# A change to a kernel

A Trainium2 kernel in raw Bass. Each change is traced through the code before it is run; then its result is given, and at the end why.

## The inputs

From the reference program:

~~~python
kernel_name = 'mk_flamingo_gated_d1_seqx_r4_92a3e9'
~~~

The reference program's inputs, by name, type and shape:

~~~text
x: float32 [16, 128, 1024]
ctx_4096: float32 [16, 128, 1024]
g_xattn: float32 [1]
g_ffn: float32 [1]
L0_xattn_Wq: float32 [128, 128]
L0_xattn_bq: float32 [128]
L0_xattn_Wk: float32 [128, 128]
L0_xattn_bk: float32 [128]
L0_xattn_Wv: float32 [128, 128]
L0_xattn_bv: float32 [128]
L0_xattn_Wo: float32 [128, 128]
L0_xattn_bo: float32 [128]
L0_ffn_gate_w: int32 [1024, 3584]
L0_ffn_gate_z: int32 [8, 3584]
L0_ffn_gate_s: float32 [8, 3584]
L0_ffn_up_w: int32 [1024, 3584]
L0_ffn_up_z: int32 [8, 3584]
L0_ffn_up_s: float32 [8, 3584]
L0_ffn_down_w: int32 [3584, 1024]
L0_ffn_down_z: int32 [28, 1024]
L0_ffn_down_s: float32 [28, 1024]
~~~

## The kernel

This version passes the check below. Parts that the changes do not touch are left out, as marked.

~~~python
import concourse.bass as bass
from concourse import mybir
from contextlib import ExitStack
def flamingo_layer(nc, x_in, ctx_in, g_xattn, g_ffn, WqT, bq, WkT, bk, WvT, bv, WoT, bo,
                   gate_w, gate_z, gate_s, up_w, up_z, up_s, down_w, down_z, down_s, out):
    fp32, fp16, bf16, i32 = mybir.dt.float32, mybir.dt.float16, mybir.dt.bfloat16, mybir.dt.int32
    ALU, ACT, AX = mybir.AluOpType, mybir.ActivationFunctionType, mybir.AxisListType
    P = 128
    B, C, T = x_in.shape
    HEADS, WIN = 8, 16
    HD = C // HEADS
    PAD = WIN // 2
    QB = 32
    KW = QB + WIN
    NJ = T // QB
    HG = 4
    GC = HG * HD
    S = 4
    JQ = NJ // S
# ... lines 20 to 33 stand in the diff
    NC = F // (P * SC)
    ROWS = B * C
    TB = 1024
    NT = ROWS // TB
    TT = TB // P
# ... lines 39 to 43 left out
    NCT = T // P
# ... lines 45 to 47 left out
    KH = NK // 2
# ... lines 49 to 52 left out
    with ctx:
        def sb(name, shape, dt, stack=ctx):
            return stack.enter_context(nc.sbuf_tensor(name, shape, dt))
        def sem(name):
            return ctx.enter_context(nc.semaphore(name))
# ... lines 58 to 62 left out
        scale = sb("scale", [P, 2, SC, 3, NK], fp32)
        def as_rows(b, n=1):
# ... lines 65 to 80 stand in the diff
        pr = sb("pr", [P, 2, 2, JQ, KW], fp32, att)
        rmax = sb("rmax", [P, 2, 2, JQ], fp32, att)
        wq = sb("wq", [P, C], fp32, att)
        wk = sb("wk", [P, C], fp32, att)
        wv = sb("wv", [P, C], fp32, att)
# ... lines 86 to 92 stand in the diff
        xr = sb("xr", [P, T], fp32, att)
        xn = sb("xn", [P, T], fp32, att)
        oT = xn
        on = as_rows(B - 1).rearrange("p (n c) -> p n c", c=C)
# ... lines 97 to 99 left out
        stats = sb("stats", [P, 2, 2, 6], fp32, att)
        mv = sb("mv", [P, 2, 2], fp32, att)
        var_eps = sb("var_eps", [P, 2], fp32, att)
# ... lines 103 to 116 stand in the diff
        w_int = sb("w_int", [P, 2, SC, 2, NK, P], fp16)
        d_int = sb("d_int", [P, 2, SC, T], fp16)
# ... lines 119 to 123 left out
        row_dram = nc.dram_tensor("rows_after_attention", (B, P, T), fp32, kind="Internal").ap()
        pair = [ctx.enter_context(nc.psum_tensor(f"bank{n}", [P, 2, HALF], fp32)) for n in range(4)]
        bank = [pair[n // 2][:, n % 2, :] for n in range(8)]
# ... lines 127 to 133 stand in the diff
        zeroed, consts_made, masks_made, gates_ready = (
# ... lines 135 to 141 stand in the diff
        stats_done, mv_done, shift_done, x_normed = (
            sem("stats_done"), sem("mv_done"), sem("shift_done"), sem("x_normed"))
        stats2_done, mv2_done, shift2_done, row_normed = (
            sem("stats2_done"), sem("mv2_done"), sem("shift2_done"), sem("row_normed"))
        residual_set = sem("residual_set")
        projected, high_taken, emptied_proj = sem("projected"), sem("high_taken"), sem("emptied_proj")
# ... lines 148 to 154 stand in the diff
        unit_ready, acc_started, summed, silu_ready, hid_ready, h_hi_ready, h_lo_ready = (
            sem("unit_ready"), sem("acc_started"), sem("summed"), sem("silu_ready"), sem("hid_ready"),
            sem("h_hi_ready"), sem("h_lo_ready"))
        down_ready, d_summed, d_scaled, d_added = (
            sem("down_ready"), sem("d_summed"), sem("d_scaled"), sem("d_added"))
        row_back = [sem(f"rows_of_block{t}_back") for t in range(NT)]
# ... lines 161 to 172 stand in the diff
        tasks = first_tasks + [t for b in range(B) for s in range(S) for part in tasks_of(b, s) for t in part]
        tasks += end_tasks
# ... lines 175 to 185 stand in the diff
        for u, kind, b in ((LAST_X, "x", B - 2), (LAST_O, "o", B - 1), (LAST_TURN, "x", B - 1)):
            last_at[u] = [(kind, b, 0), (kind, b, 1)]
        last_pair = {t: u % 4 for u, some in last_at.items() for t in some}
# ... lines 189 to 243 left out
        def _(sp):
# ... lines 245 to 249 left out
                    sp.wait_ge(x_normed, b - 1)
                sp.dma_start(rows[b % 4][:, :], x_in[b]).then_inc(x_loaded[b % 2], 16)
# ... lines 252 to 261 stand in the diff
                    sp.wait_ge(scores_ready, S * (b - 1))
                for h in range(HG):
                    for hg in range(2):
# ... lines 265 to 281 stand in the diff
                    for d in (0, KW):
# ... lines 283 to 289 stand in the diff
            load_x(1)
            for n, v in enumerate((bq, bk, bo)):
                sp.dma_start(bias[:, n:n + 1], v.rearrange("(p a) -> p a", a=1)).then_inc(bias_loaded, 16)
            for m, v in enumerate((gate_s, up_s)):
                sp.dma_start(gu_stage[m * NK:(m + 1) * NK, 0:F], v).then_inc(s_loaded, 16)
# ... lines 295 to 301 stand in the diff
                slot = n % 2
                if not first:
                    sp.wait_ge(w_cast, c * NPC + n - 1)
                if n < NGU:
                    ww, zz = ((gate_w, gate_z), (up_w, up_z))[n % 2]
                    col, k = (c * SC + n // 4) * P, n // 2 % 2 * KH
                    src = ww[k * P:(k + KH) * P, bass.ds(col, P)].rearrange("(k p) i -> p k i", p=P)
                    zrc = zz[k:k + KH, bass.ds(col, P)].partition_broadcast(P)
                else:
                    r, col = c * SC + (n - NGU) // 2, n % 2 * KH * P
                    src = down_w[bass.ds(r * P, P), col:col + KH * P].rearrange("p (k i) -> p k i", k=KH)
                    zrc = down_z[bass.ds(r, 1), col:col + KH * P].rearrange("a (k i) -> (a k) i", k=KH)\
                        .partition_broadcast(P)
                sp.dma_start(raw_w[:, slot], src).then_inc(raw_loaded[slot], 16)
                sp.dma_start(raw_z[:, slot], zrc).then_inc(raw_loaded[slot], 16)
# ... lines 317 to 325 stand in the diff
            for b in range(B):
                if b == B - 1:
# ... lines 328 to 359 left out
        def _(pool):
            nc.gpsimd.memset(minus_half[:, :], -0.5).then_inc(consts_made, 1)
# ... lines 362 to 369 stand in the diff
                pool.wait_ge(moments_ready, b + 1)
                if b:
# ... lines 372 to 387 left out
            def split_p(b, s):
# ... lines 389 to 392 left out
                src = pr[:, buf].rearrange("p g x k -> p (g x) k")
                hi, lo = halves_of_p(buf)
# ... lines 395 to 400 stand in the diff
                nc.gpsimd.tensor_tensor(raw_z[:, slot], raw_w[:, slot], raw_z[:, slot], ALU.subtract)\
                    .then_inc(zero_taken, 1)
# ... lines 403 to 433 stand in the diff
                        set_residual(b)
                    if b == B - 1 and s < N_ZERO:
                        take_zero(0, s)
# ... lines 437 to 443 stand in the diff
                nc.gpsimd.tensor_tensor(h_lo[:, q % 2, :], acc[:, q % 2, 0, :], h_hi[:, q % 2, :], ALU.subtract)\
                    .then_inc(h_lo_ready, 1)
            def add_down(c, x):
# ... lines 447 to 452 left out
                part = d_part[:, (count(0, x, False) - 1) % 2, :]
                into = oacc[:, x % NCT, x // NCT // SC % NT, :]
                nc.gpsimd.tensor_tensor(into, into, part, ALU.add).then_inc(d_added, 1)
            for n in range(N_ZERO, NGU):
                take_zero(0, n)
            def zero_sums(tile):
                if tile == 0:
                    pool.wait_ge(unit_ready, 1)
                if tile == 1:
# ... lines 462 to 468 stand in the diff
                    for at in due(c, u, 0, last):
                        take_zero(*at)
                    if first and u in ZERO_SUMS_AT:
# ... lines 472 to 483 left out
                    add_down(NC - 1, x)
# ... lines 485 to 500 stand in the diff
                        act.wait_ge(k_moved, 128 * b)
                    nc.scalar.activation(k_hl[:, 0, n * HALF:(n + 1) * HALF], src, ACT.Identity, bias=bias[:, 1:2])\
                        .then_inc(high_taken, 1)
                elif kind == "q":
                    nc.scalar.activation(q_hl[b % 2][:, 0, n * HALF:(n + 1) * HALF], src, ACT.Identity, bias=bias[:, 0:1])\
                        .then_inc(high_taken, 1)
                elif kind == "x":
                    nc.scalar.activation(xT[:, b, 0, 4 * n:4 * n + 4, :].rearrange("p k r -> p (k r)"), src,
                                         ACT.Copy, scale=XS).then_inc(high_taken, 1)
# ... lines 510 to 512 left out
            def take_pT(n):
                act.wait_ge(probs_turned, n + 1)
                for hg in range(2):
                    last = nc.scalar.activation(pT[0:2 * KW, n % 2, hg, :], turned[hg][0:2 * KW, :], ACT.Copy)
                last.then_inc(pT_ready, 1)
            def norm_x(b):
                act.wait_ge(shift_done, b + 1)
                if b:
                    act.wait_ge(projected, done("o", b - 3, 1) if b >= 3 else done("q", b - 1, 1))
                nc.scalar.activation(xn[:, :], rows[b % 4][:, :], ACT.Identity, bias=shift[:, 0:1], scale=rstd[:, 0:1])\
                    .then_inc(x_normed, 1)
# ... lines 524 to 544 left out
            for dst, src, loaded in ((wk, WkT, wk_loaded), (wq, WqT, wq_loaded), (wv, WvT, wv_loaded), (wo, WoT, wo_loaded)):
                act.dma_start(dst[:, :], src).then_inc(loaded, 16)
            act.dma_start(bv_col[:, :], bv.rearrange("(p a) -> p a", a=1)).then_inc(wo_loaded, 16)
            act.dma_start(bv_all, bv.partition_broadcast(P)).then_inc(bv_loaded, 16)
# ... lines 549 to 552 left out
            norm_x(0)
            act.wait_ge(bias_loaded, 48)
# ... lines 555 to 561 stand in the diff
            act.wait_ge(gates_ready, 1)
            act.wait_ge(bias_turned, 1)
            nc.scalar.activation(bo_sum[:, :], mixed[:, 0:1], ACT.Identity, bias=bias[:, 2:3]).then_inc(bias_summed, 1)
            act.wait_ge(bias_summed, 1)
            nc.scalar.activation(bo_g[:, :], bo_sum[:, :], ACT.Copy, scale=tanh_g[:, 0:1]).then_inc(bias_ready, 1)
            act.wait_ge(s_turned, 1)
            nc.scalar.activation(scales[:, :, 0:2, :].rearrange("p n m k -> p n (m k)"),
                                 bank[5][:, 0:F // P * 2 * NK].rearrange("p (n mk) -> p n mk", mk=2 * NK),
                                 ACT.Copy).then_inc(s_kept, 1)
            nc.scalar.activation(scales[:, :, 2, :].rearrange("p n t -> p t n"),
                                 bank[4][:, 0:NCT * (F // P)].rearrange("p (t n) -> p t n", t=NCT),
                                 ACT.Copy).then_inc(s_kept, 1)
# ... lines 574 to 596 stand in the diff
                    act.wait_ge(d_summed, count(c - 1, -1, True))
                nc.scalar.activation(scale[:, par], scales[:, bass.ds(c * SC, SC)], ACT.Copy).then_inc(scale_ready, 1)
# ... lines 599 to 661 left out
        def _(dve):
# ... lines 663 to 668 left out
            def moments_x(b):
                dve.wait_ge(x_loaded[b % 2], 16 * (b // 2 + 1))
                if b:
# ... lines 672 to 678 stand in the diff
            def soften(b, s):
# ... lines 680 to 703 stand in the diff
                    dve.wait_ge(projected, done(kind, b, n))
                    if n == 0:
                        dve.wait_ge(residual_set, b + 1)
                    row = rows[b % 4][:, n * HALF:(n + 1) * HALF]
                    nc.vector.scalar_tensor_tensor(out=row, in0=src, scalar=tanh_g[:, 0:1], in1=row,
# ... lines 709 to 722 stand in the diff
                    nc.vector.scalar_tensor_tensor(out=lo, in0=src, scalar=bias[:, 1:2], in1=hi,
                                                   op0=ALU.add, op1=ALU.subtract).then_inc(emptied_proj, 1)
                elif kind == "q":
                    hi, lo = (q_hl[b % 2][:, part, n * HALF:(n + 1) * HALF] for part in range(2))
                    nc.vector.scalar_tensor_tensor(out=lo, in0=src, scalar=bias[:, 0:1], in1=hi,
                                                   op0=ALU.add, op1=ALU.subtract).then_inc(emptied_proj, 1)
                elif kind == "x":
                    hi, lo = (xT[:, b, part, 4 * n:4 * n + 4, :].rearrange("p k r -> p (k r)") for part in range(2))
                    nc.vector.scalar_tensor_tensor(out=lo, in0=src, scalar=XS, in1=hi,
                                                   op0=ALU.mult, op1=ALU.subtract).then_inc(emptied_proj, 1)
# ... lines 733 to 735 left out
            moments_x(1)
# ... lines 737 to 764 stand in the diff
                dve.wait_ge(unit_ready, (c * NQT + q) * QG + 2 * k + m + 1)
# ... lines 766 to 819 left out
        def _(pe):
# ... lines 821 to 840 stand in the diff
                    last = nc.tensor.matmul(to[:, :], wq[:, :], xn[:, half], start=True, stop=True)
                elif kind == "t":
                    pe.wait_ge(normalized, S * b + 2 * n + 2)
# ... lines 844 to 850 stand in the diff
                    for k in range(4):
                        f = (4 * n + k) * P
                        last = nc.tensor.transpose(to[:, k * P:(k + 1) * P], xr[:, f:f + P], ident[:, :])
                last.then_inc(projected, 1)
# ... lines 855 to 866 stand in the diff
                        for of_k in range(2):
                            for jj, hg in tiles:
                                r, c = slice(GC * hg, GC * hg + GC), slice(QB * jj, QB * jj + QB)
                                t = QB * (JQ * s + JJ * jg + jj)
                                dst = score[hg][c, jg * HG * KW:(jg + 1) * HG * KW].rearrange("p (h k) -> p h k", k=KW)
                                last = nc.tensor.matmul(dst, q_hl[b % 2][r, of_q, t:t + QB], km[b % 2][r, of_k, :, t:t + KW],
                                                        start=False, stop=(jg + of_q + of_k == 3), skip_group_check=True)
                last.then_inc(scores_ready, 1)
            def turn_probs(n):
                pe.wait_ge(p_lo, n + 1)
                if n:
                    pe.wait_ge(pT_ready, n)
                for hg in range(2):
                    for x in range(JQ):
# ... lines 881 to 910 stand in the diff
            pe.wait_ge(wq_loaded, 16)
            for t in first_tasks[2:4]:
# ... lines 913 to 917 left out
            nc.tensor.matmul(mixed[:, 0:1], wo[:, :], bv_col[:, :], start=True, stop=True).then_inc(bias_turned, 1)
            pe.wait_ge(s_loaded, 48)
            for n in range(F // P):
                last = nc.tensor.transpose(bank[5][:, n * 2 * NK:(n + 1) * 2 * NK], gu_stage[0:2 * NK, n * P:(n + 1) * P],
                                           ident[0:2 * NK, 0:2 * NK])
            for n in range(NCT):
                last = nc.tensor.transpose(bank[4][:, n * (F // P):(n + 1) * (F // P)],
                                           d_stage[0:F // P, n * P:(n + 1) * P], ident[0:F // P, 0:F // P])
            last.then_inc(s_turned, 1)
            for b in range(B):
                for s in range(S):
# ... lines 929 to 950 stand in the diff
                        last = nc.tensor.matmul(dst[:, h, :], weights, rows_of(h, part),
                                                start=(part == 0), stop=(part == 1))
                return last
            def gate_up(c, u, par):
# ... lines 955 to 957 left out
                half = TT // 2
# ... lines 959 to 971 left out
            def turn_out(b, slot):
# ... lines 973 to 977 left out
                for ct_ in range(NCT):
                    last = nc.tensor.transpose(pair[slot][:, ct_ // 4, ct_ % 4 * P:(ct_ % 4 + 1) * P],
                                               oacc[:, ct_, b // TT, r:r + P], ident[:, :])
                last.then_inc(out_turned, 1)
            def one(c, par, first, last):
                for u in range(NU):
                    x = down_unit(c, u)
                    if first and u in last_at:
                        if emptied(c, u):
                            pe.wait_ge(*emptied(c, u))
                        for t in last_at[u]:
# ... lines 989 to 1004 stand in the diff
                    if u % 3 < 2:
# ... lines 1006 to 1020 left out
def kernel(**inputs):
# ... lines 1022 to 1027 left out
    for name in _INS:
# ... lines 1029 to 1031 left out
        args.append(nc.dram_tensor(f"in_{name}_dram", a.shape, _mybir.dt.from_np(a.dtype), kind="ExternalInput").ap())
    args.append(nc.dram_tensor("out_0_dram", (16, 128, 1024), _mybir.dt.float32, kind="ExternalOutput").ap())
# ... lines 1034 to 1036 left out
~~~

## The check

Each version is built for the chip and then run in the instruction-level simulator with its race detector on. The run must end, and the outputs must be finite and agree with the reference within bounds. A version can fail by a data race, a semaphore race, a deadlock, NaN or inf, wrong values, a read of memory that it has not written, or a refusal by the build. The simulator fills memory that was never written with NaN and refuses most reads of bytes that still belong to an earlier tile.

## Change 1, to the kernel above

~~~diff
--- before.py
+++ after.py
@@ -20,14 +20,10 @@
     JJ = P // QB
     JG = JQ // JJ
     HALF = 512
-    V1 = HD + 1
     EPS = 1e-5
     MASKED = -1e30
-    VW = 3
-    NV = -(-NJ // VW)
-    VSTEP = VW * QB
-    CW = T + WIN
-    VLAST = CW - VSTEP * (NV - 1)
+    VW = P // QB
+    NV = T // P
     F = gate_w.shape[1]
     NK = T // P
     SC = 2
@@ -65,16 +61,16 @@
             return xT[:, b:b + n].rearrange("p b h k r -> p (b h k r)").bitcast(fp32)
         gu_stage, d_stage = as_rows(B - 4, 4), as_rows(B - 5)
         att = ExitStack()
-        ct = sb("ct", [P, CW], fp32, att)
+        ct = sb("ct", [P, T], fp32, att)
         k_hl = sb("k_hl", [P, 2, T], fp16, att)
-        vn_hl = sb("vn_hl", [P, NV, 2, HEADS, V1], fp16, att)
+        vn_hl = sb("vn_hl", [P, NV, HEADS, 2, HD], fp16, att)
         rows = [sb("row0", [P, T], fp32, att)]
         q_hl = [sb("q_hl0", [P, 2, T], fp16, att)]
         km = [sb("km0", [P, 2, HG, T + WIN], fp16, att)]
-        vt = [sb("vt0", [P, NJ, 2, HEADS, V1], fp16, att)]
+        vt = [sb("vt0", [P, NJ, HEADS, 2, HD], fp16, att)]
         q_hl.append(sb("q_hl1", [P, 2, T], fp16, att))
         km.append(sb("km1", [P, 2, HG, T + WIN], fp16, att))
-        vt.append(sb("vt1", [P, NJ, 2, HEADS, V1], fp16, att))
+        vt.append(sb("vt1", [P, NJ, HEADS, 2, HD], fp16, att))
         rows.append(sb("row1", [P, T], fp32, att))
         p_hl = sb("p_hl", [P, 2, 2 * JQ * 2 * KW + P - 2 * KW], fp16, att)
         pT = sb("pT", [P, 2, 2, JQ * P], fp16, att)
@@ -86,7 +82,8 @@
         bias = sb("bias", [P, 3], fp32, att)
         bv_col = sb("bv_col", [P, 1], fp32, att)
         ident16 = sb("ident16", [P, P], fp16, att)
-        spread = sb("spread", [P, QB], bf16, att)
+        ones16 = sb("ones16", [P, 1], fp16, att)
+        spread = sb("spread", [P, P], bf16, att)
         window = sb("window", [P, KW], bf16, att)
         rows.append(sb("row2", [P, T], fp32, att))
         rows.append(sb("row3", [P, T], fp32, att))
@@ -103,14 +100,19 @@
         minus_half = sb("minus_half", [P, 1], fp32, att)
         rstd = sb("rstd", [P, 2], fp32, att)
         shift = sb("shift", [P, 2], fp32, att)
-        rinv = sb("rinv", [P, JG * HEADS], fp32, att)
+        rinv = sb("rinv", [P, 2, JG * HEADS], fp32, att)
+        o_sum = sb("o_sum", [P, 2, JG * HEADS, HD], fp32, att)
         bv_all = xr[:, 0:C]
-        v_pad = xr[:, C:C + HEADS * V1].bitcast(fp16).rearrange("p (a h d) -> p a h d", a=2, d=V1)
+        v_pad = xr[:, C:2 * C].bitcast(fp16).rearrange("p (h a d) -> p h a d", a=2, d=HD)
+        V_MOVES = 16 * 2 * (VW + 2)
         def halves_of_p(buf):
             at = p_hl[:, buf, 0:2 * JQ * 2 * KW].rearrange("p (x h k) -> p x h k", h=2, k=KW)
             return at[:, :, 0, :], at[:, :, 1, :]
         def slot_of(j):
             return j % VW * NV + j // VW
+        def sums_at(n):
+            at = JQ * KW + JG * HEADS * (n % 2)
+            return bank[4][:, 0:JG * HEADS] if n == S * B - 1 else score[0][:, at:at + JG * HEADS]
         att.close()
         raw_w = sb("raw_w", [P, 2, KH, P], i32)
         raw_z = sb("raw_z", [P, 2, KH, P], i32)
@@ -127,7 +129,7 @@
         proj, score, mixed = (bank[0], bank[1], bank[7]), bank[2:4], bank[6]
         turned = [half[:, :].bitcast(fp16) for half in bank[4:6]]
         all_scores = pair[1][:, :, 0:JQ * KW].rearrange("p n (j k) -> p n j k", k=KW)
-        all_mixed = mixed[:, 0:JG * HEADS * V1].rearrange("p (x d) -> p x d", d=V1)
+        all_mixed = mixed[:, 0:JG * HEADS * 2 * HD].rearrange("p (x a d) -> p x a d", a=2, d=HD)
         wv_loaded, wk_loaded, wq_loaded, wo_loaded = (
             sem("wv_loaded"), sem("wk_loaded"), sem("wq_loaded"), sem("wo_loaded"))
         bias_loaded, bv_loaded, gates_loaded = sem("bias_loaded"), sem("bv_loaded"), sem("gates_loaded")
@@ -135,7 +137,7 @@
             sem("zeroed"), sem("consts_made"), sem("masks_made"), sem("gates_ready"))
         km_zeroed = [sem("km0_zeroed"), sem("km1_zeroed")]
         bias_turned, bias_summed, bias_ready = sem("bias_turned"), sem("bias_summed"), sem("bias_ready")
-        pad_hi, pad_lo, pad_placed, ones_placed = sem("pad_hi"), sem("pad_lo"), sem("pad_placed"), sem("ones_placed")
+        pad_hi, pad_lo, pad_placed = sem("pad_hi"), sem("pad_lo"), sem("pad_placed")
         x_loaded = [sem("even_x_loaded"), sem("odd_x_loaded")]
         ctx_loaded, k_moved, v_placed, row_kept = sem("ctx_loaded"), sem("k_moved"), sem("v_placed"), sem("row_kept")
         eps_added, root_taken = [sem("eps_added"), sem("eps2_added")], [sem("root_taken"), sem("root2_taken")]
@@ -148,7 +150,8 @@
         scores_ready, max_ready, shifted, probs_ready, p_hi, p_lo = (
             sem("scores_ready"), sem("max_ready"), sem("shifted"), sem("probs_ready"), sem("p_hi"), sem("p_lo"))
         probs_turned, pT_ready, mix_ready = sem("probs_turned"), sem("pT_ready"), sem("mix_ready")
-        sums_inverted, normalized = sem("sums_inverted"), sem("normalized")
+        sums_ready, sums_inverted, mix_taken, normalized, turned_back = (
+            sem("sums_ready"), sem("sums_inverted"), sem("mix_taken"), sem("normalized"), sem("turned_back"))
         s_loaded, s_turned, s_kept = sem("s_loaded"), sem("s_turned"), sem("s_kept")
         raw_loaded = [sem("raw0_loaded"), sem("raw1_loaded")]
         zero_taken, w_cast, scale_ready = sem("zero_taken"), sem("w_cast"), sem("scale_ready")
@@ -161,12 +164,12 @@
         out_turned, out_ready = sem("out_turned"), sem("out_ready")
         stored, oacc_zeroed = sem("stored"), sem("oacc_zeroed")
         def tasks_of(b, s):
-            v, k, q = ([(kind, b + 1, n) for n in range(3 if kind == "v" else 2)] if b + 1 < B else [] for kind in "vkq")
+            v, k, q = ([(kind, b + 1, n) for n in range(2)] if b + 1 < B else [] for kind in "vkq")
             t, o = ([(kind, b - 1, n) for n in range(2)] if b else [] for kind in "to")
             x = [("x", b - 2, 0)] if b >= 2 else []
             x_end = [("x", b - 3, 1)] if b >= 3 else []
-            return ((x_end + k[:1], k[1:]), (q[:1], q[1:] + t[:1]), (v[:2], v[2:] + t[1:]), (x, o))[s]
-        first_tasks = [(kind, 0, n) for kind in "kq" for n in range(2)] + [("v", 0, n) for n in range(3)]
+            return ((x_end, k[:1], k[1:]), (q[:1], q[1:], t[:1]), (v[:1], v[1:], t[1:]), (x, o[:1], o[1:]))[s]
+        first_tasks = [(kind, 0, n) for kind in "kqv" for n in range(2)]
         end_tasks = [("x", B - 3, 1), ("t", B - 1, 0)]
         last_tasks = [("t", B - 1, 1)] + [(kind, b, n) for kind, b in (("x", B - 2), ("o", B - 1), ("x", B - 1))
                                           for n in range(2)]
@@ -175,11 +178,16 @@
         n_ring = len(tasks)
         tasks += last_tasks
         place = {t: n for n, t in enumerate(tasks)}
+        low_place = {t: n for n, t in enumerate([t for t in tasks if t[0] != "t"])}
         high_place = {t: n for n, t in enumerate([t for t in tasks if t[0] not in "ot"])}
         def done(kind, b, n):
             return place[kind, b, n] + 1
         def high_done(kind, b, n):
             return high_place[kind, b, n] + 1
+        def low_done(kind, b, n):
+            return low_place[kind, b, n] + 1
+        def bank_emptied(kind, b, n):
+            return (turned_back, 2 * b + n + 1) if kind == "t" else (emptied_proj, low_done(kind, b, n))
         LAST_MIX, LAST_T, LAST_X, LAST_O, LAST_TURN = 2, 5, 8, 11, 20
         NEXT_NORM, LAST_ADD, LAST_STD, LAST_NORM, LAST_XT = 4, 12, 13, 16, 21
         last_at = {LAST_T: [("t", B - 1, 1)]}
@@ -252,10 +260,10 @@
             def load_ctx(b):
                 if b:
                     sp.wait_ge(projected, done("k", b - 1, 1))
-                    sp.wait_ge(projected, done("v", b - 1, 2))
-                sp.dma_start(ct[:, PAD:PAD + T], ctx_in[b]).then_inc(ctx_loaded, 16)
+                    sp.wait_ge(projected, done("v", b - 1, 1))
+                sp.dma_start(ct[:, :], ctx_in[b]).then_inc(ctx_loaded, 16)
             def move_k(b):
-                sp.wait_ge(emptied_proj, done("k", b, 1))
+                sp.wait_ge(emptied_proj, low_done("k", b, 1))
                 if b < 2:
                     sp.wait_ge(km_zeroed[b % 2], 1)
                 else:
@@ -265,17 +273,20 @@
                         lo = GC * hg + HD * h
                         sp.dma_start(km[b % 2][lo:lo + HD, :, h, PAD:PAD + T], k_hl[lo:lo + HD, :, :]).then_inc(k_moved, 16)
             def place_v(b):
-                sp.wait_ge(emptied_proj, done("v", b, 2))
+                sp.wait_ge(emptied_proj, low_done("v", b, 1))
                 if b >= 2:
                     sp.wait_ge(mix_ready, S * (b - 1))
                 to = vt[b % 2]
                 for d in (0, KW):
-                    sp.dma_start(to[d:d + PAD, 1:NV], vn_hl[0:PAD, 1:NV]).then_inc(v_placed, 16)
-                    sp.dma_start(to[d + PAD:d + KW, 0:NV], vn_hl[PAD:KW, 0:NV]).then_inc(v_placed, 16)
-                    sp.dma_start(to[d:d + KW - PAD, NV:2 * NV], vn_hl[QB:QB + KW - PAD, 0:NV]).then_inc(v_placed, 16)
-                    sp.dma_start(to[d + KW - PAD:d + KW, NV:2 * NV - 1], vn_hl[QB + KW - PAD:QB + KW, 0:NV - 1])\
-                      .then_inc(v_placed, 16)
-                    sp.dma_start(to[d:d + KW, 2 * NV:NJ], vn_hl[2 * QB:2 * QB + KW, 0:NJ - 2 * NV]).then_inc(v_placed, 16)
+                    for jj in range(VW):
+                        lo, slot = QB * jj - PAD, jj * NV
+                        a, z = max(lo, 0), min(lo + KW, P)
+                        sp.dma_start(to[d + a - lo:d + z - lo, slot:slot + NV], vn_hl[a:z]).then_inc(v_placed, 16)
+                        if lo < 0:
+                            sp.dma_start(to[d:d - lo, slot + 1:slot + NV], vn_hl[P + lo:P, 0:NV - 1]).then_inc(v_placed, 16)
+                        if lo + KW > P:
+                            sp.dma_start(to[d + P - lo:d + KW, slot:slot + NV - 1], vn_hl[0:lo + KW - P, 1:NV])\
+                              .then_inc(v_placed, 16)
             def place_pads():
                 sp.wait_ge(pad_lo, 1)
                 for par in range(2):
@@ -283,7 +294,7 @@
                         sp.dma_start(vt[par][d:d + PAD, slot_of(0)], v_pad[0:PAD]).then_inc(pad_placed, 16)
                         sp.dma_start(vt[par][d + KW - PAD:d + KW, slot_of(NJ - 1)], v_pad[0:PAD]).then_inc(pad_placed, 16)
             def keep_row(b):
-                sp.wait_ge(emptied_proj, done("o", b, 1))
+                sp.wait_ge(emptied_proj, low_done("o", b, 1))
                 sp.dma_start(row_dram[b], rows[b % 4][:, :]).then_inc(row_kept, 16)
             load_x(0)
             load_ctx(0)
@@ -295,7 +306,6 @@
             sp.dma_start(d_stage[0:F // P, :], down_s).then_inc(s_loaded, 16)
             move_k(0)
             load_ctx(1)
-            sp.wait_ge(ones_placed, 4)
             place_v(0)
             place_pads()
             def load_piece(c, n, first=False):
@@ -317,9 +327,9 @@
             def first_weights(pieces):
                 for n in pieces:
                     if n == 0:
-                        sp.wait_ge(projected, done("v", B - 1, 2))
+                        sp.wait_ge(projected, done("v", B - 1, 1))
                         sp.wait_ge(k_moved, 128 * B)
-                        sp.wait_ge(v_placed, 160 * B)
+                        sp.wait_ge(v_placed, V_MOVES * B)
                         sp.wait_ge(row_kept, 16 * (B - 3))
                         sp.wait_ge(scores_ready, S * (B - 1))
                     load_piece(0, n, n < 2)
@@ -362,8 +372,7 @@
             nc.gpsimd.memset(ident[:, :], 0.0).then_inc(consts_made, 1)
             nc.gpsimd.memset(spread[:, :], 0.0).then_inc(consts_made, 1)
             nc.gpsimd.memset(window[:, :], 0.0).then_inc(consts_made, 1)
-            nc.gpsimd.memset(ct[:, 0:PAD], 0.0).then_inc(zeroed, 1)
-            nc.gpsimd.memset(ct[:, PAD + T:CW], 0.0).then_inc(zeroed, 1)
+            nc.gpsimd.memset(ones16[:, :], 1.0).then_inc(zeroed, 1)
             for buf in range(2):
                 nc.gpsimd.memset(p_hl[:, buf, 2 * JQ * 2 * KW:], 0.0).then_inc(zeroed, 1)
             def inverse_std(b, which, moments_ready, used, made):
@@ -395,6 +404,15 @@
                 nc.gpsimd.tensor_copy(hi, src).then_inc(p_hi, 1)
                 pool.wait_ge(p_hi, n + 1)
                 nc.gpsimd.tensor_tensor(lo, src, hi, ALU.subtract).then_inc(p_lo, 1)
+            def normalize(n):
+                b, s = n // S, n % S
+                pool.wait_ge(mix_taken, n + 1)
+                pool.wait_ge(sums_inverted, n + 1)
+                if b:
+                    pool.wait_ge(projected, done("t", b - 1, s // 2))
+                nc.gpsimd.tensor_tensor(on[:, JG * s:JG * (s + 1), :].rearrange("p g (h d) -> p (g h) d", d=HD),
+                                        o_sum[:, n % 2], rinv[:, n % 2].unsqueeze(2).to_broadcast([P, JG * HEADS, HD]),
+                                        ALU.mult).then_inc(normalized, 1)
             def take_zero(c, n):
                 slot = n % 2
                 pool.wait_ge(raw_loaded[slot], (c * (NPC // 2) + n // 2 + 1) * 32)
@@ -403,31 +421,28 @@
             pool.wait_ge(consts_made, 4)
             nc.gpsimd.affine_select(out=ident[:, :], in_=ident[:, :], compare_op=ALU.not_equal, fill=1.0,
                                     base=0, pattern=[[-1, P]], channel_multiplier=1).then_inc(masks_made, 1)
-            for lo in (0, GC):
-                if lo:
-                    pool.wait_ge(masks_made, 3)
-                sp_rows, win = spread[lo:lo + QB, :], window[lo:lo + QB, :]
-                nc.gpsimd.affine_select(out=sp_rows, in_=sp_rows, compare_op=ALU.not_equal, fill=1.0, base=0,
+            for jj in range(JJ):
+                if jj:
+                    pool.wait_ge(masks_made, 1 + jj)
+                at = spread[0:QB, QB * jj:QB * jj + QB]
+                nc.gpsimd.affine_select(out=at, in_=at, compare_op=ALU.not_equal, fill=1.0, base=0,
                                         pattern=[[-1, QB]], channel_multiplier=1).then_inc(masks_made, 1)
-                nc.gpsimd.affine_select(out=win, in_=win, compare_op=ALU.is_ge, fill=MASKED, base=0,
-                                        pattern=[[1, KW]], channel_multiplier=-1).then_inc(masks_made, 1)
-            for n, lo in enumerate((0, GC)):
-                pool.wait_ge(masks_made, 5 + n)
-                win = window[lo:lo + QB, :]
-                nc.gpsimd.affine_select(out=win, in_=win, compare_op=ALU.is_ge, fill=MASKED, base=WIN - 1,
-                                        pattern=[[-1, KW]], channel_multiplier=1).then_inc(masks_made, 1)
-            pool.wait_ge(masks_made, 7)
+            win = window[0:QB, :]
+            nc.gpsimd.affine_select(out=win, in_=win, compare_op=ALU.is_ge, fill=MASKED, base=0,
+                                    pattern=[[1, KW]], channel_multiplier=-1).then_inc(masks_made, 1)
+            pool.wait_ge(masks_made, 2 + JJ)
+            nc.gpsimd.affine_select(out=win, in_=win, compare_op=ALU.is_ge, fill=MASKED, base=WIN - 1,
+                                    pattern=[[-1, KW]], channel_multiplier=1).then_inc(masks_made, 1)
+            pool.wait_ge(masks_made, 3 + JJ)
             inverse_std(0, 0, mv_done, x_normed, shift_done)
             nc.gpsimd.tensor_copy(ident16[:, :], ident[:, :]).then_inc(masks_made, 1)
-            nc.gpsimd.memset(vn_hl[:, :, 0, :, HD], 1.0).then_inc(ones_placed, 1)
-            nc.gpsimd.memset(vn_hl[:, :, 1, :, HD], 0.0).then_inc(ones_placed, 1)
-            nc.gpsimd.memset(v_pad[:, 0, :, HD], 1.0).then_inc(ones_placed, 1)
-            nc.gpsimd.memset(v_pad[:, 1, :, HD], 0.0).then_inc(ones_placed, 1)
             inverse_std(1, 0, mv_done, x_normed, shift_done)
             nc.gpsimd.memset(km[1][:, :, :, :].rearrange("p a h t -> p (a h t)").bitcast(fp32), 0.0)\
                 .then_inc(km_zeroed[1], 1)
             for b in range(B):
                 for s in range(S):
+                    if S * b + s >= 3:
+                        normalize(S * b + s - 3)
                     if s == 1 and b >= 2:
                         inverse_std(b - 2, 1, mv2_done, row_normed, shift2_done)
                     if s == 2:
@@ -437,7 +452,10 @@
                     split_p(b, s)
                     if s == 3 and b + 2 < B:
                         inverse_std(b + 2, 0, mv_done, x_normed, shift_done)
+            normalize(S * B - 3)
+            normalize(S * B - 2)
             inverse_std(B - 2, 1, mv2_done, row_normed, shift2_done)
+            normalize(S * B - 1)
             def low_hidden(c, q):
                 c, q = (c - 1, NQT - 1) if q < 0 else (c, q)
                 pool.wait_ge(h_hi_ready, c * NQT + q + 1)
@@ -462,7 +480,7 @@
                     pool.wait_ge(unit_ready, 3)
                 if tile == EARLY_TILES:
                     pool.wait_ge(row_kept, 16 * B)
-                    pool.wait_ge(emptied_proj, len(tasks))
+                    pool.wait_ge(emptied_proj, len(low_place))
                 nc.gpsimd.memset(oacc[:, tile], 0.0).then_inc(oacc_zeroed, 1)
             def one(c, par, first, last):
                 for u in range(NU):
@@ -485,16 +503,17 @@
         @block.scalar
         def _(act):
             def take_high(kind, b, n):
-                if kind in "ot":
+                if kind == "o":
                     return
                 act.wait_ge(projected, done(kind, b, n))
                 src = bank_of(kind, b, n)
-                if kind == "v":
+                if kind == "t":
+                    nc.scalar.activation(oT[:, n * HALF:(n + 1) * HALF], src, ACT.Copy).then_inc(turned_back, 1)
+                elif kind == "v":
                     if n == 0 and b:
-                        act.wait_ge(v_placed, 160 * b)
-                    m = min(4, NV - 4 * n)
-                    nc.scalar.activation(vn_hl[:, 4 * n:4 * n + m, 0, :, 0:HD],
-                                         src[:, 0:m * C].rearrange("p (n h d) -> p n h d", h=HEADS, d=HD), ACT.Copy)\
+                        act.wait_ge(v_placed, V_MOVES * b)
+                    nc.scalar.activation(vn_hl[:, 4 * n:4 * n + 4, :, 0, :],
+                                         src.rearrange("p (n h d) -> p n h d", h=HEADS, d=HD), ACT.Copy)\
                         .then_inc(high_taken, 1)
                 elif kind == "k":
                     if n == 0 and b:
@@ -555,7 +574,7 @@
             for t in first_tasks[:4]:
                 take_high(*t)
             act.wait_ge(bv_loaded, 16)
-            nc.scalar.activation(v_pad[:, 0, :, 0:HD], bv_all.rearrange("p (h d) -> p h d", d=HD), ACT.Copy, scale=-1.0)\
+            nc.scalar.activation(v_pad[:, :, 0, :], bv_all.rearrange("p (h d) -> p h d", d=HD), ACT.Copy, scale=-1.0)\
                 .then_inc(pad_hi, 1)
             for t in first_tasks[4:]:
                 take_high(*t)
@@ -574,23 +593,25 @@
             for b in range(B):
                 for s in range(S):
                     n = S * b + s
-                    if s == 0 and b + 1 < B:
-                        norm_x(b + 1)
+                    behind_scores, behind_mix, behind_turn = tasks_of(b, s)
+                    for t in behind_scores:
+                        take_high(*t)
                     exp(n)
-                    before, after = tasks_of(b, s)
-                    for t in before:
+                    for t in behind_mix:
                         take_high(*t)
                     if n:
                         take_pT(n - 1)
-                    for t in after:
+                    for t in behind_turn:
                         take_high(*t)
+                    if s == 0 and b + 1 < B:
+                        norm_x(b + 1)
                     if s == 1 and b >= 2:
                         norm_row(b - 2)
                     if b == B - 1 and 1 <= s <= N_CAST:
                         cast_piece(0, s - 1, 0)
+            take_pT(S * B - 1)
             for t in end_tasks:
                 take_high(*t)
-            take_pT(S * B - 1)
             def take_scales(c, par):
                 if not isinstance(c, int) or c >= 2:
                     act.wait_ge(summed, (c - 1) * NQT * QS)
@@ -672,7 +693,7 @@
                     dve.wait_ge(shift_done, b)
                 moments(b, 0, stats_done, mv_done)
             def moments_row(b):
-                dve.wait_ge(emptied_proj, done("o", b, 1))
+                dve.wait_ge(emptied_proj, low_done("o", b, 1))
                 if b:
                     dve.wait_ge(shift2_done, b)
                 moments(b, 1, stats2_done, mv2_done)
@@ -680,24 +701,25 @@
                 n, buf = S * b + s, (S * b + s) % 2
                 dve.wait_ge(scores_ready, n + 1)
                 nc.vector.tensor_reduce(rmax[:, buf], all_scores, AX.X, ALU.max).then_inc(max_ready, 1)
+                if n >= 3:
+                    invert_sums(n - 3)
                 dve.wait_ge(max_ready, n + 1)
                 if n >= 2:
                     dve.wait_ge(p_lo, n - 1)
                 nc.vector.tensor_tensor(pr[:, buf], all_scores,
                                         rmax[:, buf].unsqueeze(3).to_broadcast([P, 2, JQ, KW]),
                                         ALU.subtract).then_inc(shifted, 1)
-            def normalize(n):
-                b, s = n // S, n % S
+            def invert_sums(n):
+                dve.wait_ge(sums_ready, n + 1)
+                if n >= 2:
+                    dve.wait_ge(normalized, n - 1)
+                nc.vector.reciprocal(rinv[:, n % 2], sums_at(n)).then_inc(sums_inverted, 1)
+            def take_mix(n):
                 dve.wait_ge(mix_ready, n + 1)
-                if n:
-                    dve.wait_ge(normalized, n)
-                nc.vector.reciprocal(rinv[:, :], all_mixed[:, :, HD]).then_inc(sums_inverted, 1)
-                dve.wait_ge(sums_inverted, n + 1)
-                if b:
-                    dve.wait_ge(projected, done("t", b - 1, s // 2))
-                nc.vector.tensor_tensor(on[:, JG * s:JG * (s + 1), :].rearrange("p g (h d) -> p (g h) d", d=HD),
-                                        all_mixed[:, :, 0:HD], rinv[:, :].unsqueeze(2).to_broadcast([P, JG * HEADS, HD]),
-                                        ALU.mult).then_inc(normalized, 1)
+                if n >= 2:
+                    dve.wait_ge(normalized, n - 1)
+                nc.vector.tensor_reduce(o_sum[:, n % 2], all_mixed.rearrange("p x a d -> p x d a"), AX.X, ALU.add)\
+                    .then_inc(mix_taken, 1)
             def take_low(kind, b, n):
                 src = bank_of(kind, b, n)
                 if kind == "o":
@@ -709,14 +731,11 @@
                                                    op0=ALU.mult, op1=ALU.add).then_inc(emptied_proj, 1)
                     return
                 if kind == "t":
-                    dve.wait_ge(projected, done(kind, b, n))
-                    nc.vector.tensor_copy(oT[:, n * HALF:(n + 1) * HALF], src).then_inc(emptied_proj, 1)
                     return
                 dve.wait_ge(high_taken, high_done(kind, b, n))
                 if kind == "v":
-                    m = min(4, NV - 4 * n)
-                    hi, lo = (vn_hl[:, 4 * n:4 * n + m, part, :, 0:HD] for part in range(2))
-                    nc.vector.tensor_tensor(lo, src[:, 0:m * C].rearrange("p (n h d) -> p n h d", h=HEADS, d=HD), hi,
+                    hi, lo = (vn_hl[:, 4 * n:4 * n + 4, :, part, :] for part in range(2))
+                    nc.vector.tensor_tensor(lo, src.rearrange("p (n h d) -> p n h d", h=HEADS, d=HD), hi,
                                             ALU.subtract).then_inc(emptied_proj, 1)
                 elif kind == "k":
                     hi, lo = (k_hl[:, part, n * HALF:(n + 1) * HALF] for part in range(2))
@@ -737,28 +756,38 @@
             for t in first_tasks:
                 take_low(*t)
             dve.wait_ge(pad_hi, 1)
-            nc.vector.scalar_tensor_tensor(out=v_pad[:, 1, :, 0:HD], in0=bv_all.rearrange("p (h d) -> p h d", d=HD),
-                                           scalar=-1.0, in1=v_pad[:, 0, :, 0:HD],
+            nc.vector.scalar_tensor_tensor(out=v_pad[:, :, 1, :], in0=bv_all.rearrange("p (h d) -> p h d", d=HD),
+                                           scalar=-1.0, in1=v_pad[:, :, 0, :],
                                            op0=ALU.mult, op1=ALU.subtract).then_inc(pad_lo, 1)
             dve.wait_ge(gates_ready, 1)
             for b in range(B):
                 for s in range(S):
                     n = S * b + s
                     soften(b, s)
+                    if n:
+                        for t in tasks_of((n - 1) // S, (n - 1) % S)[2]:
+                            take_low(*t)
+                    for t in tasks_of(b, s)[0]:
+                        take_low(*t)
                     if n >= 2:
-                        normalize(n - 2)
-                    for part in tasks_of(b, s):
-                        for t in part:
-                            take_low(*t)
+                        take_mix(n - 2)
+                    for t in tasks_of(b, s)[1]:
+                        take_low(*t)
                     if s == 0 and b >= 2:
                         moments_row(b - 2)
                     if s == 3 and b + 2 < B:
                         moments_x(b + 2)
-            normalize(S * B - 2)
+            dve.wait_ge(sums_ready, S * B - 1)
+            invert_sums(S * B - 3)
+            invert_sums(S * B - 2)
+            for t in tasks_of(B - 1, S - 1)[2]:
+                take_low(*t)
+            take_mix(S * B - 2)
             for t in end_tasks:
                 take_low(*t)
             moments_row(B - 2)
-            normalize(S * B - 1)
+            take_mix(S * B - 1)
+            invert_sums(S * B - 1)
             def add_unit(c, u, par):
                 q, t, i, k, m = quarter(u)
                 n = (c * NQT + q) * QS + 2 * k + m - 2
@@ -821,20 +850,18 @@
             def project(kind, b, n):
                 to = bank_of(kind, b, n)
                 if (kind, b, n) not in last_pair and place[kind, b, n] >= len(proj):
-                    pe.wait_ge(emptied_proj, place[kind, b, n] - len(proj) + 1)
+                    pe.wait_ge(*bank_emptied(*tasks[place[kind, b, n] - len(proj)]))
                 half = slice(n * HALF, (n + 1) * HALF)
                 if kind == "v":
                     if n == 0:
                         pe.wait_ge(ctx_loaded, 16 * (b + 1))
-                    for m in range(min(4, NV - 4 * n)):
-                        at = (4 * n + m) * VSTEP
-                        many = min(P, CW - at)
-                        last = nc.tensor.matmul(to[0:many, m * C:(m + 1) * C], ct[:, at:at + many], wv[:, :],
-                                                start=True, stop=True)
+                    for m in range(4):
+                        at = (4 * n + m) * P
+                        last = nc.tensor.matmul(to[:, m * C:(m + 1) * C], ct[:, at:at + P], wv[:, :], start=True, stop=True)
                 elif kind == "k":
                     if n == 0:
                         pe.wait_ge(ctx_loaded, 16 * (b + 1))
-                    last = nc.tensor.matmul(to[:, :], wk[:, :], ct[:, PAD + n * HALF:PAD + (n + 1) * HALF],
+                    last = nc.tensor.matmul(to[:, :], wk[:, :], ct[:, half],
                                             start=True, stop=True)
                 elif kind == "q":
                     pe.wait_ge(x_normed, b + 1)
@@ -844,7 +871,7 @@
                     for g in range(4):
                         last = nc.tensor.transpose(to[:, g * P:(g + 1) * P], on[:, 4 * n + g, :], ident[:, :])
                 elif kind == "o":
-                    pe.wait_ge(emptied_proj, done("t", b, 1))
+                    pe.wait_ge(*bank_emptied("t", b, n))
                     last = nc.tensor.matmul(to[:, :], wo[:, :], oT[:, half], start=True, stop=True)
                 elif kind == "x":
                     pe.wait_ge(row_normed, b + 1)
@@ -855,12 +882,11 @@
             def scores(b, s):
                 if s == 0:
                     pe.wait_ge(k_moved, 128 * (b + 1))
-                    pe.wait_ge(emptied_proj, done("q", b, 1))
+                    pe.wait_ge(emptied_proj, low_done("q", b, 1))
                 tiles = [(jj, hg) for jj in range(JJ) for hg in range(2)]
-                for jj, hg in tiles:
-                    r, c = slice(GC * hg, GC * hg + GC), slice(QB * jj, QB * jj + QB)
-                    nc.tensor.matmul(score[hg][c, 0:JQ * KW].rearrange("p (x k) -> p x k", k=KW), spread[r, :],
-                                     window[r, :].unsqueeze(1).to_broadcast([GC, JQ, KW]),
+                for hg in range(2):
+                    nc.tensor.matmul(score[hg][:, 0:JQ * KW].rearrange("p (x k) -> p x k", k=KW), spread[:, :],
+                                     window[:, :].unsqueeze(1).to_broadcast([P, JQ, KW]),
                                      start=True, stop=False, skip_group_check=True)
                 for jg in range(JG):
                     for of_q in range(2):
@@ -881,30 +907,38 @@
                         at = (hg * JQ + x) * 2 * KW
                         last = nc.tensor.transpose(turned[hg][:, x * P:(x + 1) * P], p_hl[:, n % 2, at:at + P], ident16[:, :])
                 last.then_inc(probs_turned, 1)
+            def add_up(n):
+                pe.wait_ge(pT_ready, n + 1)
+                for jg in range(JG):
+                    for h in range(HEADS):
+                        x = jg * HEADS + h
+                        at = (jg * HG + h % HG) * P
+                        last = nc.tensor.matmul(sums_at(n)[:, x:x + 1], pT[0:2 * KW, n % 2, h // HG, at:at + P],
+                                                ones16[0:2 * KW, :], start=True, stop=True, skip_group_check=True)
+                last.then_inc(sums_ready, 1)
             def mix(n):
                 b, s = n // S, n % S
                 if s == 0:
-                    pe.wait_ge(v_placed, 160 * (b + 1))
+                    pe.wait_ge(v_placed, V_MOVES * (b + 1))
                 if n == 0:
                     pe.wait_ge(pad_placed, 128)
                     pe.wait_ge(bias_summed, 1)
                 pe.wait_ge(pT_ready, n + 1)
                 if n:
-                    pe.wait_ge(normalized, n)
+                    pe.wait_ge(mix_taken, n)
                 for jg in range(JG):
                     for h in range(HEADS):
-                        to = (jg * HEADS + h) * V1
-                        for part in range(2):
-                            for jj in range(JJ):
-                                c = slice(QB * jj, QB * jj + QB)
-                                at = (jg * HG + h % HG) * P + QB * jj
-                                last = nc.tensor.matmul(
-                                    mixed[c, to:to + V1], pT[0:2 * KW, n % 2, h // HG, at:at + QB],
-                                    vt[b % 2][0:2 * KW, slot_of(JQ * s + JJ * jg + jj), part, h, :],
-                                    start=(part == 0), stop=(part == 1))
+                        to = (jg * HEADS + h) * 2 * HD
+                        for jj in range(JJ):
+                            c = slice(QB * jj, QB * jj + QB)
+                            at = (jg * HG + h % HG) * P + QB * jj
+                            last = nc.tensor.matmul(
+                                mixed[c, to:to + 2 * HD], pT[0:2 * KW, n % 2, h // HG, at:at + QB],
+                                vt[b % 2][0:2 * KW, slot_of(JQ * s + JJ * jg + jj), h].rearrange("p a d -> p (a d)"),
+                                start=True, stop=True)
                 last.then_inc(mix_ready, 1)
-            pe.wait_ge(zeroed, 4)
-            pe.wait_ge(masks_made, 8)
+            pe.wait_ge(zeroed, 3)
+            pe.wait_ge(masks_made, 4 + JJ)
             pe.wait_ge(wk_loaded, 16)
             for t in first_tasks[:2]:
                 project(*t)
@@ -929,22 +963,29 @@
                     n = S * b + s
                     if n:
                         pe.wait_ge(shifted, n)
+                    if n >= 3:
+                        add_up(n - 3)
                     scores(b, s)
+                    behind_scores, behind_mix, behind_turn = tasks_of(b, s)
+                    for t in behind_scores:
+                        project(*t)
                     if n >= 2:
                         mix(n - 2)
-                    before, after = tasks_of(b, s)
-                    for t in before:
+                    for t in behind_mix:
                         project(*t)
                     if n == 1:
                         pe.wait_ge(s_kept, 2)
                     if n:
                         turn_probs(n - 1)
-                    for t in after:
+                    for t in behind_turn:
                         project(*t)
+            pe.wait_ge(shifted, S * B)
+            add_up(S * B - 3)
+            add_up(S * B - 2)
             mix(S * B - 2)
+            turn_probs(S * B - 1)
             for t in end_tasks:
                 project(*t)
-            turn_probs(S * B - 1)
             def integer_product(dst, weights, rows_of):
                 for h in range(2):
                     for part in range(2):
@@ -989,16 +1030,20 @@
                             project(*t)
                     if first and u == LAST_MIX:
                         mix(S * B - 1)
+                        add_up(S * B - 1)
                     if u % 3 == 2 and x is None:
                         continue
                     if first and u - 4 in last_at:
-                        pe.wait_ge(emptied_proj, done(*last_at[u - 4][-1]))
+                        pe.wait_ge(*bank_emptied(*last_at[u - 4][-1]))
                     if first and u == 0:
-                        pe.wait_ge(emptied_proj, n_ring)
+                        for t in tasks[n_ring - len(proj):n_ring]:
+                            pe.wait_ge(*bank_emptied(*t))
                     if first and u == 1:
-                        pe.wait_ge(shifted, S * B)
+                        pe.wait_ge(sums_inverted, S * B - 1)
                     if first and u == LAST_MIX + 1:
-                        pe.wait_ge(normalized, S * B)
+                        pe.wait_ge(mix_taken, S * B)
+                    if first and u == LAST_MIX + 4:
+                        pe.wait_ge(sums_inverted, S * B)
                     wait = emptied(c, u)
                     if wait:
                         pe.wait_ge(*wait)
~~~

### Trace

1. Hunks in order (B=16, C=128, T=1024, HD=16, KW=48, JQ=8, JJ=4, JG=2, 64 steps n).
- Constants: VW=4, NV=8, V1 gone.
- Buffers: `ct` unpadded; `vn_hl`, `vt`, `v_pad` laid out (h, a, d); new `ones16`, `o_sum`; `rinv` doubled; `spread` [P,P].
- `V_MOVES`, `sums_at` (bank 2, bank 4), `all_mixed` (bank 6).
- Semaphores: `ones_placed` out; `sums_ready`, `mix_taken`, `turned_back` in.
- `tasks_of` in three parts; `low_done`, `bank_emptied`.
- SP: `load_ctx`, `move_k`, `place_v`, `keep_row`, `first_weights` counts.
- Pool: memsets, `normalize`, masks, tail.
- ACT: takes "t", order changed.
- DVE: `invert_sums`, `take_mix`, order.
- PE: `project`, mask matmul, `add_up`, `mix`, waits in `one`.

2. `place_v` geometry. jj=0: lo=-8, `to[d+8:d+48, 0:8]` from `vn_hl[0:40]`, halo `to[d:d+8, 1:8]` from `vn_hl[120:128, 0:7]`. jj=1, 2: lo=24, 56, one DMA each. jj=3: lo=88, `to[d:d+40, 24:32]`, halo `to[d+40:d+48, 24:31]` from `vn_hl[0:8, 1:8]`. Slots 0 and 31 keep 8 open rows, which `place_pads` fills (`slot_of(31)`=31). Six DMAs per d, two d, 16 each: 192 = `V_MOVES`. `slot_of(4m+jj)` = 8jj+m matches.

3. Can increments of `place_v(b+1)` meet PE's `v_placed` wait for b? `mix(4b)` waits in step 4b+2, before v(b+1,1) is projected, and `place_v(b+1)` waits on `low_done("v", b+1, 1)`. ACT's wait for 192·b also precedes its first `vn_hl` write. The removed `ones_placed` wait guarded only the removed memsets.

4. Masks. `masks_made`: ident 1, four `spread` blocks 2 to 5, window 6, wait `2 + JJ`=6, second select 7, wait 7, `ident16` 8; PE waits `4 + JJ`=8. `zeroed`: `ones16` plus two `p_hl` memsets = 3. `spread` rows 0:32 hold four identities and the other rows are zero, so output partition p receives `window[p % 32]` over columns 0:384.

5. Do the sums survive in bank 2? `sums_at` gives columns 384:400 or 400:416. `add_up(n-3)` runs before `scores(n)`, whose `start=True` matmul writes 0:384. The Trainium skill, "PSUM — Partial Sum Buffer", states that such a matmul clears the written-bits of the bank and leaves the data. The sums stay readable, and no `add_up` falls inside the open score group.

6. Bank 2 collision between PE and DVE? `invert_sums(n-3)` sits in `soften(n)` after `scores_ready >= n+1`. PE's next write there follows `pe.wait_ge(shifted, n+1)`, raised by the subtract issued after the reciprocal. The same skill page calls the VectorE queue strict FIFO; the printed `take_pT` likewise signals on its last instruction only. PE has no direct wait on `sums_inverted` in the loop, so this order rests on the queue. Tail: `add_up(61)` and `add_up(62)` follow `shifted >= 64`; DVE waits `sums_ready >= 63` before either read; u=1 waits `sums_inverted >= 63`.

7. `pT` lifetime. `add_up(n-3)` reads parity (n-1)%2. `take_pT(n-1)` overwrites it after `probs_turned >= n`, raised by `turn_probs(n-1)`, later on PE; "PSUM — Partial Sum Buffer" has matmuls completing in program order. In the tail `turn_probs(63)` follows `add_up(61)`. `add_up(63)` writes bank 4 after `pT_ready >= 64`, so ACT has finished with `turned`; u=6 waits `sums_inverted >= 64`.

8. Values and operands. `mix` writes 32 columns per (jg, h), 16·32 = 512 fp32, one bank. The reduce over `a` replaces the old accumulation over `part`. The sum over 96 rows against ones equals the old ones column, pads included. Column x = jg·8+h agrees in `sums_at`, `o_sum` and `on`. Pool's multiply reads `o_sum`, `rinv` and writes `on`, all SBUF. Each new DVE instruction has one PSUM input.

9. Double buffers. `take_mix(n)` and `invert_sums(n)` wait `normalized >= n-1`, which is `normalize(n-2)`, the last reader of that parity. `mix(n)` waits `mix_taken >= n`; u=3 waits for 64.

10. Cycle in the loop? Step 6 (b=1, s=2): PE ends with t(0,1), needing `normalized >= 4`. Pool's `normalize(3)` opens its step 6 and needs `mix_taken >= 4` (DVE step 5) and `sums_inverted >= 4` (`soften(6)`, after `scores(6)`, already issued). `turn_probs(5)` needs `split_p(5)`, behind `normalize(2)`, fed by `soften(5)`. `normalize(4)` needs t(0,0), from PE step 5. Every wait points backward.

11. Tail. t(15,0) needs `normalized >= 62`: `normalize(61)` needs `take_mix(61)` (DVE step 63) and `invert_sums(61)`, which needs 60. `invert_sums(62)` needs `normalize(60)`, in Pool step 63. ACT's `take_pT(63)` and PE's `turn_probs(63)` both moved ahead of `end_tasks`. `normalize(63)` holds Pool until u=2, ahead of `take_zero(0, N_ZERO...)`; `N_ZERO` and the weight waits of u=0, 1 are left out.

12. Counters. DVE empties turn(n-1), scores(n), mix(n), which is `tasks` order without "t", so `low_done` is exact. ACT follows `tasks` order, and t(b,n) is increment 2b+n+1 of `turned_back`. The ring wait looks three tasks back: t(0,0) waits on k(2,1), emptied right after `soften(5)`. The ACT loop that takes `last_at` tasks, including t(15,1), is left out.

13. Alias `oT = xn`. ACT's "t" copy waits `projected >= done("t")`, later than q(b+2,0) and q(b+2,1). o(b,n) waits on `turned_back` for its own half. `norm_x(3)` waits `done("o", 0, 1)`. All three hand-overs have a semaphore.

14. Overlay after `att.close()`. Buffers guarded in `first_weights`: 5·4096 + 16640 = 37120 bytes, formerly 39072. `raw_w`, `raw_z`, `w_int`, `d_int` total 4096+4096+16384+8192 = 32768, still inside. `vt1` now starts at 74240 and `row1` at 90624. The declarations of `acc`, `d_part` and `oacc` are left out, so their overlap cannot be summed. The attention total shrinks.

15. Weighing. No printed line yields a certain fault: counts, indices, banks and wait chains agree on first, middle and last trips. The riskiest new access is the reciprocal of `sums_at` in score bank 2, held apart from PE by `dve.wait_ge(scores_ready, n + 1)` before it and `pe.wait_ge(shifted, n)` after it. Lesser risks are the shifted overlay and the unprinted tail. The version is expected to pass.

Verdict before the run: it passes the check (chance of passing: 77 in 100).

### Result

The version passed the check. It also gave the right result on a Trainium2 chip.

## Why change 1 passed

A near version failed with a data race:

~~~text
PsumBankConflict: PSUM bank conflict (core 0): PE WRITE(bank1) and the earlier DVE READ(bank1) both use PSUM bank 2, partitions 0-31, and nothing orders them: the earlier instruction is DVE instruction #496 and engine PE is only synchronized with DVE instructions through #492.
Prior Instruction I-7541 : DVE Reciprocal wait:S[normalized]>=60 out=[dt.float32@rinv_set+16:[[32, 128], [1, 16]]] in=[dt.float32@bank1_set+400:[[1024, 128], [1, 16]]]  update:S[sums_inverted]++1
[cut]
~~~

From that version to this one:

~~~diff
--- before.py
+++ after.py
@@ -778,4 +778,5 @@
                     if s == 3 and b + 2 < B:
                         moments_x(b + 2)
+            dve.wait_ge(sums_ready, S * B - 1)
             invert_sums(S * B - 3)
             invert_sums(S * B - 2)
~~~

The weakest place was the tail of PSUM bank 2. After `pe.wait_ge(shifted, S * B)`, PE issues `add_up(61)` and `add_up(62)` back to back, writing columns 400:416 and 384:400 of `score[0]`. On its own, `invert_sums(61)` waits on PE only through `sums_ready >= 62`, which `add_up(61)` raises, so its reciprocal can read the bank while `add_up(62)` writes it.

The message fits. I-7541 waits `normalized>=60`, reads at +400 and writes `rinv` at +16, which is `invert_sums(61)`. The PE write is cut from the message and is likely a matmul of `add_up(62)`.

The deciding rule comes from the Trainium skill, "PSUM — Partial Sum Buffer": two engines on one bank and quadrant collide even on disjoint columns. The message agrees with it.

The added `dve.wait_ge(sums_ready, S * B - 1)` demands 63, so both `add_up` calls finish before either read. `pe.wait_ge(sums_inverted, S * B - 1)` then holds PE at u=1 until both reads end.

Inside the loop no such line is needed. Each reciprocal follows `dve.wait_ge(scores_ready, n + 1)` and is issued ahead of the subtract that raises `shifted`, on which PE waits before its next `add_up`. The near version on a chip: not run.

The trace in hindsight. Step 6 decided it: it asked about the bank 2 collision and quoted the tail wait `sums_ready >= 63`, the line the near version lacks. Step 15 ranked the in-loop reciprocal as riskiest, while the near version broke in the tail.

Step 6 rested the in-loop order on the VectorE queue; the race detector accepted that order. Steps 11, 12 and 14 rested on left-out lines (`N_ZERO`, the ACT loop over `last_at`, the declarations of `acc`, `d_part` and `oacc`). The pass settles those doubts for the check, and the chip run gave the right result.

To carry over. When a small result is parked in spare columns of a PSUM bank that PE keeps writing, check every read of it against the next PE write to that bank, whatever the columns. Check the loop's tail separately, where two producer calls can stand back to back without the wait that separated them inside the loop.
